# A change to a kernel

A Trainium2 kernel in Tile for eight cores. Each change is traced through the code before it is run; then its result is given, and at the end why.

## The inputs

From the reference program:

~~~python
kernel_name = 'mk_decoder_postln_d1_seqx_r4_79042a'
~~~

The reference program's inputs, by name, type and shape, before any split over the cores:

~~~text
x: bfloat16 [2, 512, 1024]
ctx_4096: bfloat16 [2, 1024, 1024]
L0_attn_attn_qkvw: bfloat16 [1024, 3072]
L0_attn_attn_qkvb: bfloat16 [3072]
L0_attn_attn_ow: bfloat16 [1024, 1024]
L0_attn_attn_ob: bfloat16 [1024]
L0_xattn_x1_scale: bfloat16 [1]
L0_xattn_x1_zp: bfloat16 [1]
L0_xattn_x2_scale: bfloat16 [1]
L0_xattn_x2_zp: bfloat16 [1]
L0_ffn_W_base: bfloat16 [1024, 1024]
L0_ffn_b_base: bfloat16 [1024]
L0_ffn_W_router: bfloat16 [8, 1024]
L0_ffn_A: bfloat16 [8, 16, 1024]
L0_ffn_B: bfloat16 [8, 1024, 16]
~~~

## The kernel

This version passes the check below. Parts that the changes do not touch are left out, as marked.

~~~python
import random
import concourse.bass as bass
from concourse import mybir
from concourse.libnrt import PhysicalAddress, get_dma_mask_from_physical, logical_to_physical_core_id
from concourse.masks import make_identity
from concourse.kernels.custom_comms.mesh import (
    tile_mesh_allgather_device,
    tile_mesh_alltoall_device,
)
ALL = ("core_a", "core_b", "hbm")
GROUPS = [list(range(8))]
def input_shard_spec():
    return {
        "x": ("core_a", None, None),
        "ctx_4096": ("core_a", None, None),
        "L0_ffn_W_base": (ALL, None),
        "L0_ffn_A": (None, None, ALL),
        "L0_ffn_B": (None, ALL, None),
    }
dt = mybir.dt
A = mybir.AluOpType
F = mybir.ActivationFunctionType
AX = mybir.AxisListType
E = mybir.EngineType
BF, F32 = dt.bfloat16, dt.float32
HD = 32
SM = 1.0 / 32.0**0.5
NORM2_MAX = 420.0
class Plan:
    def __init__(self, free, switch=0.1):
        self.free = free
        self.switch = switch
        self.ops = []
    def add(self, eng, cost, fn, *deps, lag=None, tail=0.0, at=0.0, mode="full"):
        ends = mode if isinstance(mode, tuple) else (mode, mode)
        self.ops.append(dict(eng=eng, cost=cost, fn=fn, deps=deps, lag=lag, tail=tail, at=at, out=[], mode=ends))
        n = len(self.ops) - 1
        for d in deps:
            self.ops[d]["out"].append(n)
        return n
    def lag(self, a, b):
        if a["lag"] is not None:
            return a["lag"]
        if a["eng"] == "pe":
            return 0.0 if b["eng"] == "pe" else 0.2
        return 0.14
    def prepare(self):
        ops = self.ops
        for o in reversed(ops):
            o["path"] = o["cost"] + max([self.lag(o, ops[n]) + ops[n]["path"] for n in o["out"]] + [o["tail"]])
            o["wait"] = [(d, self.lag(ops[d], o)) for d in o["deps"]]
    def place(self, noise):
        ops = self.ops
        busy = {e: [] for e in self.free}
        starts = [0.0] * len(ops)
        ends = [0.0] * len(ops)
        prio = [0.0] * len(ops)
        for n in reversed(range(len(ops))):
            prio[n] = max([ops[n]["path"] + noise[n]] + [prio[k] + 1e-6 for k in ops[n]["out"]])
        for n in sorted(range(len(ops)), key=lambda n: -prio[n]):
            o = ops[n]
            start = max(o["at"], self.free[o["eng"]])
            for d, lag in o["wait"]:
                start = max(start, ends[d] + lag)
            cost, slots = o["cost"], busy[o["eng"]]
            where = len(slots)
            for i, (a, b) in enumerate(slots):
                if start + cost <= a:
                    where = i
                    break
                if b > start:
                    start = b
            starts[n], ends[n] = start, start + cost
            slots.insert(where, (start, ends[n]))
        return starts
    def timed(self, starts):
        ops = self.ops
        order = sorted(range(len(ops)), key=lambda n: (starts[n], -ops[n]["cost"], n))
        free = dict(self.free)
        real = [0.0] * len(ops)
        ends = [0.0] * len(ops)
        mode = "full"
        last = 0.0
        for n in order:
            o = ops[n]
            start = max(o["at"], free[o["eng"]])
            for d, lag in o["wait"]:
                start = max(start, ends[d] + lag)
            end = start + o["cost"]
            if o["eng"] == "pe":
                if o["mode"][0] != mode:
                    end += self.switch
                mode = o["mode"][1]
            real[n], ends[n] = start, end
            free[o["eng"]] = end
            last = max(last, end + o["tail"])
        return last, sum(real) / len(real), order, real, ends
    def improve(self, seed, tries):
        ops, rng = self.ops, random.Random(seed)
        noise = [0.0] * len(ops)
        best = self.timed(self.place(noise))
        for _ in range(tries):
            scale = rng.choice((0.1, 0.4, 1.0))
            share = rng.choice((0.03, 0.1, 0.3))
            new = [x + rng.uniform(-scale, scale) if rng.random() < share else x for x in noise]
            got = self.timed(self.place(new))
            if got[:2] <= best[:2]:
                best, noise = got, new
        for _ in range(3 * tries):
            scale = rng.choice((0.2, 0.6, 1.5))
            share = rng.choice((0.01, 0.03, 0.1))
            starts = [x + rng.uniform(-scale, scale) if rng.random() < share else x for x in best[3]]
            for n, o in enumerate(ops):
                for d in o["deps"]:
                    if starts[n] <= starts[d]:
                        starts[n] = starts[d] + 1e-6
            got = self.timed(starts)
            if got[:2] <= best[:2]:
                best = got
        return best
    def run(self, filler=None, tries=0, seeds=1):
        self.prepare()
        best = min((self.improve(seed, tries) for seed in range(seeds)), key=lambda got: got[:2])
        last = self.free["pe"]
        for n in best[2]:
            o = self.ops[n]
            if o["eng"] == "pe":
                if filler:
                    filler(best[3][n] - last)
                last = best[4][n]
            o["fn"]()
def kernel(tc, ins, outs):
    nc = tc.nc
    out = outs[0]
    x = ins["x"][0]
    with (
        tc.sbuf_pool(name="c", bufs=1) as cp,
        tc.sbuf_pool(name="st", bufs=2) as sp,
        tc.sbuf_pool(name="s1", bufs=1) as s1,
        tc.psum_pool(name="misc", bufs=1) as pm,
    ):
        pool_s = tc.psum_pool(name="big", bufs=3)
        pb = pool_s.__enter__()
        pc = [None]
        pid = nc.partition_id()
        own = pid % 4
        bat4 = (pid // 4) * 4
        def T(shape, dtype, name):
            return cp.tile(shape, dtype, name=name)
        nc.scalar.preload_act_table_set("natural_log_exp_and_others")
        wz = T([128, 512], BF, "wz")
        nc.vector.memset(wz[:], 0.0)
        w = T([128, 8, 3, 256], BF, "w")
        qw = ins["L0_attn_attn_qkvw"].rearrange("(k p) (t c) -> p k t c", p=128, t=3)
        xT = T([128, 8, 512], BF, "xT")
        def load_w(eng, t, h):
            k4 = slice(h * 4, h * 4 + 4)
            eng.dma_start(out=w[:, k4, t, :], in_=qw[:, k4, t, bass.ds(own * 256, 256)])
        def load_xT(c, n=2, eng=nc.sync):
            eng.dma_start_transpose(out=xT[:, c : c + n, :], in_=x[:, c * 128 : (c + n) * 128])
        for h in range(2):
            for t in range(2):
                load_w(nc.scalar, t, h)
        qb = T([4, 128], BF, "qb")
        qbr = ins["L0_attn_attn_qkvb"].rearrange("(t g p) -> t g p", t=3, g=8)
        for t in range(2):
            nc.scalar.dma_start(out=qb[2 * t : 2 * t + 2, :], in_=qbr[t, bass.ds(own * 2, 2), :])
        sc = T([128, 4], BF, "sc")
        load_xT(0, 3)
        load_xT(3, 3)
        load_xT(6, 1)
        load_xT(7, 1)
        nc.sync.dma_start(out=w[:, :, 2, :], in_=qw[:, :, 2, bass.ds(own * 256, 256)])
        vb = T([128, 256], BF, "vb")
        nc.sync.dma_start(
            out=vb[:],
            in_=ins["L0_attn_attn_qkvb"]
            .rearrange("(o t c) -> o t c", o=1, t=3)[:, 2, bass.ds(own * 256, 256)]
            .to_broadcast([128, 256]),
        )
        for i, n in enumerate(("x1_scale", "x1_zp", "x2_scale", "x2_zp")):
            nc.sync.dma_start(
                out=sc[:, i : i + 1],
                in_=ins["L0_xattn_" + n].rearrange("(o c) -> o c", o=1).to_broadcast([128, 1]),
            )
        GW = [T([128, 8, 256], BF, f"GW{i}") for i in range(4)]
        GAB = T([128, 8, 256], BF, "GAB")
        gs = T([128, 1280], BF, "gs")
        nc.sync.dma_start_transpose(
            out=gs[:, 0:1024].rearrange("p (k o) -> p k o", k=8), in_=ins["L0_ffn_W_base"][:, :]
        )
        ident = T([128, 128], BF, "ident")
        make_identity(nc, ident[:])
        ow = T([128, 8, 1024], BF, "ow")
        owr = ins["L0_attn_attn_ow"].rearrange("(k p) n -> p k n", p=128)
        ctx = T([128, 8, 1024], BF, "ctx")
        cr = ins["ctx_4096"][0].rearrange("(k p) n -> p k n", p=128)
        b8 = T([128, 2, 128], BF, "b8")
        nc.gpsimd.memset(b8[:], 0.0)
        am = T([128, 128], BF, "am")
        bm = T([128, 8, 16], BF, "bm")
        wr = T([8, 1024], BF, "wr")
        for k in range(0, 8, 2):
            nc.sync.dma_start(out=ctx[:, k : k + 2], in_=cr[:, k : k + 2])
        nc.sync.dma_start(out=am[:], in_=ins["L0_ffn_A"].rearrange("e r d -> (e r) d"))
        nc.sync.dma_start(out=wr[:], in_=ins["L0_ffn_W_router"][:, :])
        nc.sync.dma_start(out=bm[:], in_=ins["L0_ffn_B"].rearrange("e o r -> o e r"))
        nc.sync.dma_start(out=b8[0:8, 0, :], in_=ins["L0_attn_attn_ob"].rearrange("(j c) -> j c", j=8))
        nc.sync.dma_start(out=b8[0:8, 1, :], in_=ins["L0_ffn_b_base"].rearrange("(j c) -> j c", j=8))
        for k in range(0, 8, 2):
            nc.sync.dma_start(out=ow[:, k : k + 2], in_=owr[:, k : k + 2])
        mean = T([128, 128], BF, "mean")
        nc.vector.memset(mean[:], 1.0 / 1024.0)
        sel = T([128, 8, 64], BF, "sel")
        hsel = T([128, 4], BF, "hsel")
        nc.vector.memset(hsel[:], 0.0)
        for h in range(4):
            nc.vector.memset(hsel[h * 32 : h * 32 + 32, h : h + 1], 1.0)
        onef = T([128, 1], F32, "onef")
        nc.vector.memset(onef[:], 1.0)
        va = T([128, 4, 8, 33], BF, "va")
        nc.vector.memset(va[:, :, :, 32:33], 1.0)
        ya = [
            ctx[:, 4 * u : 4 * u + 4].rearrange("p k n -> p (k n)").rearrange("p (r f) -> p r f", r=8) for u in range(2)
        ]
        qbf = T([128, 2, 2], F32, "qbf")
        scf = T([128, 4], F32, "scf")
        inv = T([128, 4], F32, "inv")
        ss = T([128, 6], F32, "ss")
        nc.vector.memset(ss[:, 5:6], 1e-5)
        def scale_constants():
            nc.vector.tensor_copy(out=scf[:], in_=sc[:])
            nc.vector.reciprocal(out=inv[:], in_=scf[:])
            nc.vector.tensor_tensor(out=ss[:, 0:1], in0=inv[:, 0:1], in1=inv[:, 2:3], op=A.mult)
            nc.vector.tensor_scalar(
                out=ss[:, 1:2], in0=ss[:, 0:1], scalar1=ss[:, 0:1], scalar2=1e-5, op0=A.mult, op1=A.mult
            )
            nc.vector.tensor_scalar(out=ss[:, 2:3], in0=scf[:, 1:2], scalar1=-1.0, scalar2=None, op0=A.mult)
            nc.vector.tensor_scalar(out=ss[:, 3:4], in0=scf[:, 3:4], scalar1=-1.0, scalar2=None, op0=A.mult)
        qT = T([128, 2, 512], BF, "qT")
        kT = T([128, 2, 512], BF, "kT")
        qk = (qT, kT)
        def proj_qk(g):
            if g:
                ps = [pm.tile([128, 512], F32, name=n)[:] for n in ("m0", "m1")]
            else:
                ps = [pb.tile([128, 512], F32, name="S")[:] for _ in range(2)]
            def evacuate_q():
                for u in range(2):
                    nc.vector.tensor_scalar(
                        out=qT[:, g, u * 256 : u * 256 + 256].rearrange("p (i t) -> p i t", i=4),
                        in0=ps[0].rearrange("p (i u t) -> p u i t", u=2, i=4)[:, u],
                        scalar1=qbf[:, 0, g : g + 1],
                        scalar2=None,
                        op0=A.add,
                    )
            order = [(kt, t) for kt in range(8) for t in range(2)]
            if g:
                order.sort(key=lambda n: n[1])
            for kt, t in order:
                nc.tensor.matmul(
                    ps[t],
                    lhsT=w[:, kt, t, g * 128 : g * 128 + 128],
                    rhs=xT[:, kt, :],
                    start=kt == 0,
                    stop=kt == 7,
                )
                if g and kt == 7 and t == 0:
                    evacuate_q()
                yield
            if not g:
                evacuate_q()
            for h in range(2):
                c = slice(h * 256, h * 256 + 256)
                if g == 0:
                    nc.scalar.activation(
                        out=kT[:, g, c], in_=ps[1][:, c], func=F.Identity, bias=qbf[:, 1, g : g + 1]
                    )
                else:
                    nc.vector.tensor_scalar(
                        out=kT[:, g, c], in0=ps[1][:, c], scalar1=qbf[:, 1, g : g + 1], scalar2=None, op0=A.add
                    )
        def proj_v(jp):
            ps = pm.tile([128, 2, 256], F32, name=("m0", "m1")[jp])
            for jj in range(2):
                j = jp * 2 + jj
                for kt in range(8):
                    nc.tensor.matmul(
                        ps[:, jj, :],
                        lhsT=xT[:, kt, j * 128 : j * 128 + 128],
                        rhs=w[:, kt, 2, :],
                        start=kt == 0,
                        stop=kt == 7,
                    )
                    if kt % 2:
                        yield
            nc.vector.tensor_tensor(
                out=va[:, jp * 2 : jp * 2 + 2, :, 0:32],
                in0=ps[:].rearrange("p j (h d) -> p j h d", h=8),
                in1=vb[:].rearrange("p (h d) -> p h d", h=8).unsqueeze(1).to_broadcast([128, 2, 8, 32]),
                op=A.add,
            )
        pT = [T([128, 8, 4, 256], BF, f"pT{u}") for u in range(2)]
        cn = [T([128, 2, 2, 4, 32], BF, f"cn{u}") for u in range(2)]
        def queries(g, u):
            return qT[:, g, u * 256 : u * 256 + 256]
        def scores(u, g):
            for jp in range(2):
                S = [pb.tile([128, 2, 2, 256], F32, name="S") for _ in range(2)]
                for jj in range(2):
                    for h in range(4):
                        j = jp * 2 + jj
                        r = slice(h * 32, h * 32 + 32)
                        nc.tensor.matmul(
                            S[h // 2][:, h % 2, jj, :],
                            lhsT=kT[r, g, j * 128 : j * 128 + 128],
                            rhs=queries(g, u)[r],
                            start=True,
                            stop=True,
                        )
                for hp in range(2):
                    h0 = g * 4 + hp * 2
                    nc.scalar.activation(
                        out=pT[u][:, h0 : h0 + 2, jp * 2 : jp * 2 + 2, :], in_=S[hp][:], func=F.Exp, scale=SM
                    )
                yield
        def pv(u, g):
            pt = pm.tile([128, 2, 4, 33], F32, name=("m0", "m1")[g])
            n = 0
            for jp in range(2):
                for hp in range(2):
                    for hh in range(2):
                        for jj in range(2):
                            for qc in range(2):
                                h = hp * 2 + hh
                                j = jp * 2 + jj
                                nc.tensor.matmul(
                                    pt[:, qc, h, :],
                                    lhsT=pT[u][:, g * 4 + h, j, qc * 128 : qc * 128 + 128],
                                    rhs=va[:, j, g * 4 + h, :],
                                    start=n == 0,
                                    stop=j == 3,
                                    skip_group_check=True,
                                )
                                n += 1
                    if hp:
                        yield
            rd = sp.tile([128, 2, 4, 1], F32, name="rd")
            nc.vector.reciprocal(out=rd[:], in_=pt[:, :, :, 32:33])
            nc.vector.tensor_tensor(
                out=cn[u][:, g], in0=pt[:, :, :, 0:32], in1=rd[:].to_broadcast([128, 2, 4, 32]), op=A.mult
            )
        def safe_attention(u):
            for g in range(2):
                for h in range(4):
                    for qc in range(2):
                        r = slice(h * 32, h * 32 + 32)
                        S = pc[0].tile([128, 512], F32, name="c10")
                        nc.tensor.matmul(
                            S[:], lhsT=queries(g, u)[r, qc * 128 : qc * 128 + 128], rhs=kT[r, g, :], start=True, stop=True
                        )
                        mx = sp.tile([128, 1], F32, name="fmx")
                        nc.vector.reduce_max(out=mx[:], in_=S[:], axis=AX.X)
                        nc.vector.tensor_scalar(out=mx[:], in0=mx[:], scalar1=-SM, scalar2=None, op0=A.mult)
                        p = sp.tile([128, 4, 128], BF, name="fp")
# ... lines 366 to 368 left out
                        tp = pc[0].tile([128, 4, 128], BF, name="c00")
                        for j in range(4):
                            nc.tensor.transpose(tp[:, j, :], p[:, j, :], ident[:])
                        fT = sp.tile([128, 4, 128], BF, name="fT")
                        nc.vector.tensor_copy(out=fT[:], in_=tp[:])
                        pt = pc[0].tile([128, 33], F32, name="s0")
                        for j in range(4):
                            nc.tensor.matmul(
                                pt[:], lhsT=fT[:, j, :], rhs=va[:, j, g * 4 + h, :], start=j == 0, stop=j == 3
                            )
                        rd = sp.tile([128, 1], F32, name="frd")
# ... lines 380 to 388 left out
        def pack_transpose(u):
            tp = pm.tile([128, 2, 2, 128], BF, name=("m1", "m0")[u])
            for g in range(2):
                for qc in range(2):
                    nc.tensor.transpose(tp[:, g, qc, :], cn[u][:, g, qc].rearrange("p h d -> p (h d)"), ident[:])
            return tp
        def pack_copy(u, tp):
            nc.vector.tensor_copy(
                out=cc_src[u][:, bass.ds(bat4, 4), 0:128].rearrange("p s (g t) -> p s g t", g=2),
                in_=tp[:].rearrange("p g c (i t) -> p (c i) g t", i=2),
            )
        def pack(u):
            pack_copy(u, pack_transpose(u))
        def exchange_send(u, cc=None):
            if cc is None:
                tile_mesh_alltoall_device(tc, cc_dst[u][:], cc_src[u][:], replica_groups=GROUPS, stream="safe")
            else:
                n = cc.remote_dma_broadcast_einops(
                    cc_dst[u][:], cc_src[u][:], remote_sem=cc.sems[u], rearrange="R P S F -> S P R F"
                )
                cc.wait_inc(cc.sems[u], n, acquire=[cc_dst[u][:]])
        def exchange_recv(u, eng):
            eng.tensor_copy(
                out=cT[u][:].rearrange("p (s g) t -> p s g t", g=2),
                in_=cc_dst[u][:, bass.ds(bat4, 4), 0:128].rearrange("p s (g t) -> p s g t", g=2),
            )
        def gather(cc, sem, dst, src):
            n = cc.remote_dma_broadcast_einops(dst, src, remote_sem=cc.sems[sem], repeat="R p f -> S p R f")
            cc.wait_inc(cc.sems[sem], n, acquire=[dst])
# ... lines 418 to 423 left out
                def phys(r):
                    return PhysicalAddress.from_phys(logical_to_physical_core_id(base + r, node), node_id=node)
# ... lines 426 to 448 left out
        def bank_pair(u, shape=(128, 4, 64)):
            return [pc[0].tile(list(shape), F32, name=f"c{u}{h}") for h in range(2)]
        def small(u):
            return pc[0].tile([128, 512], F32, name=f"s{u}")
        def add_means(mp, x):
            for k in range(8):
                nc.tensor.matmul(
                    mp,
                    lhsT=q2m[:, k : k + 1].to_broadcast([128, 128]),
                    rhs=x[:, k, :],
                    start=k == 0,
                    stop=k == 7,
                    skip_group_check=True,
                )
        def chain(P, u, src, q2_ready=(), m_ready=(), w_ready=(), ab_ready=(), b_ready=()):
            D = {}
            us = slice(u * 64, u * 64 + 64)
            mm = nc.tensor.matmul
            act, dve, pe = "act", "dve", "pe"
            def open_o():
                D["po"] = bank_pair(u)
            def resid_o(h):
                po = D["po"]
                for jj in range(4):
                    mm(
                        po[h][:, jj, :],
                        lhsT=ident[:],
                        rhs=xo[:, h * 4 + jj, us],
                        start=jj == 0,
                        stop=False,
                        skip_group_check=True,
                    )
                mm(po[h][:], lhsT=b8[:, 0, :], rhs=sel[:, H4[h], :], start=False, stop=False, skip_group_check=True)
            def weights(ps, wt, x, h, kts, last):
                for kt in kts:
                    for jj in range(4):
                        j = h * 4 + jj
                        mm(
                            ps[h][:, jj, :],
                            lhsT=wt[:, kt, j * 128 : j * 128 + 128],
                            rhs=x[:, kt, :],
                            start=last is None and kt == 0 and jj == 0,
                            stop=kt == last,
                            skip_group_check=True,
                        )
            rs = []
            for h in range(2):
                def f(h=h):
                    if h == 0:
                        open_o()
                    resid_o(h)
                rs.append(P.add(pe, 0.27, f, *rs))
            xp = s1.tile([128, 2, 8, 64], BF, name=f"xp{u}")
# ... lines 502 to 520 left out
            def stats():
                D["st"] = small(u)[:, 0:128].rearrange("p (a t) -> p a t", a=2)
                for kt in range(8):
                    mm(D["st"], lhsT=mean[:], rhs=xp[:, :, kt, :], start=kt == 0, stop=kt == 7)
            st = P.add(pe, 0.53, stats, *mom, prev, lag=0.2)
            m = s1.tile([128, 64], F32, name=f"m{u}")
            v = s1.tile([128, 64], F32, name=f"vr{u}")
            r = s1.tile([128, 64], F32, name=f"r{u}")
            t = s1.tile([128, 8, 64], F32, name=f"t{u}")
            y1 = s1.tile([128, 8, 64], F32, name=f"v{u}")
            q1u = s1.tile([128, 8, 64], dt.uint8, name=f"q1u{u}")
            q1 = s1.tile([128, 8, 64], BF, name=f"q1{u}")
            x1 = s1.tile([128, 8, 64], BF, name=f"x1{u}")
            x2 = s1.tile([128, 8, 64], BF, name=f"x2{u}")
            x2b = s1.tile([128, 8, 64], BF, name=f"x2b{u}")
            rb = r[:].unsqueeze(1).to_broadcast([128, 4, 64])
            mb = m[:].unsqueeze(1).to_broadcast([128, 4, 64])
            ms = P.add(act, 0.1, lambda: nc.scalar.activation(out=v[:], in_=D["st"][:, 0, :], func=F.Square), st)
            mc = P.add(act, 0.1, lambda: nc.scalar.copy(out=m[:], in_=D["st"][:, 0, :]), st)
# ... lines 540 to 581 left out
            def means():
                D["sm"] = small(u)
                add_means(D["sm"][:, 0:64], q1)
            def x_part(h, k):
                if h == 0 and k == 0:
                    D["px"] = bank_pair(u)
                weights(D["px"], q2, q1, h, range(k * 4, k * 4 + 4), None)
            def x_resid(h):
                for jj in range(4):
                    mm(
                        D["px"][h][:, jj, :],
                        lhsT=ident[:],
                        rhs=x1[:, h * 4 + jj, :],
                        start=False,
                        stop=True,
                        skip_group_check=True,
                    )
# ... lines 599 to 604 left out
            mz = s1.tile([128, 64], F32, name=f"mb{u}")
            xq = s1.tile([128, 8, 64], BF, name=f"xq{u}")
            mb2 = mz[:].unsqueeze(1).to_broadcast([128, 4, 64])
            mc = P.add(act, 0.1, lambda: nc.scalar.copy(out=mz[:], in_=D["sm"][:, 0:64]), me)
            var = ()
# ... lines 610 to 623 left out
                def vsum(h=h):
                    for kt in range(4 * h, 4 * h + 4):
                        mm(D["sm"][:, 64:128], lhsT=mean[:], rhs=xq[:, kt, :], start=kt == 0, stop=kt == 7)
# ... lines 627 to 643 left out
            def piece(j):
                return D["pf"][j // 2 % 2][j // 4 * 64 : j // 4 * 64 + 64, j % 2 * 128 : j % 2 * 128 + 128]
            def logits():
                D["lp"] = pm.tile([64, 8], F32, name="m1")
                for kt in range(8):
                    mm(D["lp"][:], lhsT=x2[:, kt, :], rhs=wrT[:, kt, :], start=kt == 0, stop=kt == 7)
            def lora_in():
                D["s3"] = small(u)
                for kt in range(8):
                    mm(D["s3"][:, 192:256], lhsT=GAB[:, kt, 0:128], rhs=x2[:, kt, :], start=kt == 0, stop=kt == 7)
            def resid(c):
                for j in (0, 4, 1, 5, 2, 6, 3, 7):
                    if j // 2 % 2 == c:
                        mm(piece(j), lhsT=x2b[:, j, :], rhs=ident[:], start=False, stop=False, skip_group_check=True)
            def ffn(c, kts):
                if c == 0 and kts[0] == 0:
# ... lines 660 to 671 left out
            def lora_out(c):
                for h in range(2):
                    mm(
                        D["pf"][c][h * 64 : h * 64 + 64, :],
                        lhsT=hw[:],
                        rhs=GAB[:, 4 * h + 2 * c : 4 * h + 2 * c + 2, 128:256],
                        start=False,
                        stop=True,
                        skip_group_check=True,
                    )
            xb = P.add(
                "pool",
                1.1,
                lambda: nc.gpsimd.tensor_tensor(
                    out=x2b[:], in0=x2[:], in1=bT[:].unsqueeze(2).to_broadcast([128, 8, 64]), op=A.add
                ),
                *x2s,
# ... lines 689 to 705 left out
            phs = s1.tile([128, 64], F32, name=f"phs{u}")
            m8 = s1.tile([64, 8], F32, name=f"m8{u}")
            nm = s1.tile([64, 1], F32, name=f"nm{u}")
            ex_ = s1.tile([64, 8], F32, name=f"ex{u}")
            cm = s1.tile([64, 8], F32, name=f"cm{u}")
            sm = s1.tile([64, 1], F32, name=f"sm{u}")
            rs_ = s1.tile([64, 1], F32, name=f"rs{u}")
            cmx = s1.tile([128, 8, 16], BF, name=f"cmx{u}")
            nc.gpsimd.memset(cmx[64:128], 0.0)
            hw = s1.tile([128, 64], BF, name=f"hw{u}")
# ... lines 716 to 735 left out
            n = P.add(
                dve,
                0.2,
                lambda: nc.vector.tensor_scalar(
                    out=cmx[0:64],
                    in0=cm[:].unsqueeze(2).to_broadcast([64, 8, 16]),
                    scalar1=rs_[:],
                    scalar2=None,
# ... lines 744 to 747 left out
            def expand():
                for h in range(2):
                    hs = slice(64 * h, 64 * h + 64)
                    mm(
                        D["s3"][hs, 256:320],
                        lhsT=cmx[:].rearrange("p e r -> p (e r)")[:, hs],
                        rhs=ident[:, 0:64],
                        start=True,
                        stop=True,
                        skip_group_check=True,
                    )
# ... lines 759 to 767 left out
            bn = s1.tile([128, 2, 6], F32, name=f"bn{u}")
            mv = s1.tile([128, 2], F32, name=f"mv{u}")
            m2 = s1.tile([128, 2], F32, name=f"m2{u}")
            lv = s1.tile([128, 1], F32, name=f"lv{u}")
            r3 = s1.tile([128, 1], F32, name=f"r3{u}")
            zc = s1.tile([128, 256], F32, name=f"zc{u}")
            nb = s1.tile([128, 1], F32, name=f"nb{u}")
            y = s1.tile([128, 512], BF, name=f"y{u}")
# ... lines 776 to 789 left out
            def pair_means():
                for h in range(2):
                    hs = slice(64 * h, 64 * h + 64)
                    mm(
                        D["s3"][hs, 320:322],
                        lhsT=pair[:, hs],
                        rhs=mv[:],
                        start=True,
                        stop=True,
                        skip_group_check=True,
                    )
            n = P.add(pe, 0.15, pair_means, n, lag=0.2, mode="half")
            e2 = P.add(dve, 0.07, lambda: nc.vector.tensor_copy(out=m2[:], in_=D["s3"][:, 320:322]), n)
            n = P.add(
                dve,
                0.13,
                lambda: nc.vector.scalar_tensor_tensor(
                    out=lv[:], in0=m2[:, 0:1], scalar=m2[:, 0:1], in1=m2[:, 1:2], op0=A.mult, op1=A.subtract
                ),
                e2,
            )
            if u:
                n1 = P.add(
                    dve,
                    0.39,
                    lambda: nc.vector.tensor_scalar(
                        out=zc[:], in0=D["pf"][0][:], scalar1=m2[:, 0:1], scalar2=None, op0=A.subtract
                    ),
                    e2,
                )
            n = P.add(
                act, 0.2, lambda: nc.scalar.activation(out=lv[:], in_=lv[:], func=F.Ln, bias=ss[:, 5:6], scale=-1.0), n
            )
            n = P.add(act, 0.1, lambda: nc.scalar.activation(out=r3[:], in_=lv[:], func=F.Exp, scale=-0.5), n)
            if not u:
                n1 = P.add(
                    dve,
                    0.13,
                    lambda: nc.vector.tensor_scalar(
                        out=nb[:], in0=m2[:, 0:1], scalar1=r3[:], scalar2=-1.0, op0=A.mult, op1=A.mult
                    ),
                    n,
                )
            def scaled(c):
                return lambda: nc.vector.tensor_scalar(
                    out=y[:, c * 256 : c * 256 + 256],
                    in0=D["pf"][c][:],
                    scalar1=m2[:, 0:1],
                    scalar2=r3[:],
                    op0=A.subtract,
                    op1=A.mult,
                )
            if u:
                y0 = P.add(
                    dve,
                    0.27,
                    lambda: nc.vector.tensor_scalar(
                        out=y[:, 0:256], in0=zc[:], scalar1=r3[:], scalar2=None, op0=A.mult
                    ),
                    n,
                    n1,
                )
                y1_ = P.add(dve, 0.45, scaled(1), y0, lag=-0.3)
            else:
                y0 = P.add(dve, 0.45, scaled(0), n, e2)
                y1_ = P.add(
                    act,
                    0.45,
                    lambda: nc.scalar.activation(
                        out=y[:, 256:512], in_=D["pf"][1][:], func=F.Identity, scale=r3[:], bias=nb[:]
                    ),
                    n1,
                )
            return y0, y1_
        orr = out.rearrange("b (i u t) f -> u t (b i) f", i=4, u=2)
        def store(u, h, c, r, src, eng=nc.sync):
            o = h.start * 8 + c.start
            eng.dma_start(out=orr[u][:, r, o : o + c.stop - c.start], in_=src)
        def run(gen):
            for _ in gen:
                pass
        sq = T([128, 2, 2, 512], BF, "sq")
        def squares(g, eng=nc.vector):
            for t in range(2):
                eng.tensor_tensor(out=sq[:, t, g], in0=qk[t][:, g], in1=qk[t][:, g], op=A.mult)
        def bound_check():
            n2 = pb.tile([128, 64], F32, name="S")
            for n in range(16):
                t, g, j = n // 8, n // 4 % 2, n % 4
                nc.tensor.matmul(
                    n2[:, n * 4 : n * 4 + 4],
                    lhsT=sq[:, t, g, j * 128 : j * 128 + 128],
                    rhs=hsel[:],
                    start=True,
                    stop=True,
                )
            big = T([128, 64], F32, "bigc")
            cnt = T([128, 1], F32, "cnt")
            nc.vector.tensor_scalar(
                out=big[:], in0=n2[:], scalar1=NORM2_MAX, scalar2=None, op0=A.is_gt, op1=A.add, accum_out=cnt[:]
            )
            nc.vector.tensor_copy(out=cc_src[1][:, :, 128:129], in_=cnt[:].unsqueeze(1).to_broadcast([128, 8, 1]))
        def quantise(k):
            nc.gpsimd.tensor_scalar(
                out=cu[:, k], in0=ctx[:, k], scalar1=inv[:, 2:3], scalar2=scf[:, 3:4], op0=A.mult, op1=A.add
            )
        def unbias(k):
            acc = q2s[:, k : k + 1]
            if k < 5:
                nc.vector.tensor_scalar(
                    out=q2[:, k], in0=cu[:, k], scalar1=ss[:, 3:4], scalar2=None, op0=A.add, op1=A.add, accum_out=acc
                )
            else:
                nc.scalar.activation(out=q2[:, k], in_=cu[:, k], func=F.Identity, bias=ss[:, 3:4], accum_out=acc)
        def share_transpose():
            tp = pm.tile([128, 3, 128], BF, name="m1")
            nc.tensor.transpose(tp[:, 0, :], am[:], ident[:])
            nc.tensor.transpose(tp[:, 2, 64:72], b8[0:8, 1, :], ident[0:8, 0:8])
            nc.tensor.transpose(tp[:, 1, :], bm[:].rearrange("o e r -> o (e r)"), ident[:])
            for k in range(8):
                nc.tensor.transpose(tp[:, 2, k * 8 : k * 8 + 8], wr[:, k * 128 : k * 128 + 128], ident[0:8, 0:8])
            return tp
        def share_copy(tp):
            nc.vector.tensor_copy(out=gs[:, 1024:1152], in_=tp[:, 0, :])
            nc.vector.tensor_scalar(out=gs[:, 1152:1280], in0=tp[:, 1, :], scalar1=2.0, scalar2=None, op0=A.mult)
            nc.vector.tensor_copy(out=bT[:], in_=tp[:, 2, 64:72])
            nc.vector.tensor_copy(out=wrT[:].rearrange("p k e -> p (k e)"), in_=tp[:, 2, 0:64])
        q2 = T([128, 8, 1024], BF, "q2")
        cu = T([128, 8, 1024], dt.uint8, "cu")
        q2s = T([128, 8], F32, "q2s")
        q2m = T([128, 8], dt.float16, "q2m")
        wrT = T([128, 8, 8], BF, "wrT")
        xo = T([128, 8, 128], BF, "xo")
        bT = T([128, 8], BF, "bT")
        with tc.manual_schedule(engines={E.PE, E.Pool, E.DVE, E.Activation}):
            wu = pb.tile([128, 512], F32, name="S")
            for _ in range(8):
                nc.tensor.matmul(wu[:], lhsT=wz[:, 0:128], rhs=wz[:], start=True, stop=True)
            def drain(gen, n):
                for _ in range(n):
                    next(gen, None)
            first = proj_qk(0)
            drain(first, 14)
            tp = pm.tile([128, 2, 2], BF, name="m1")
            nc.tensor.transpose(tp[:].rearrange("p t g -> p (t g)"), qb[:], ident[0:4, 0:4])
            nc.vector.tensor_copy(out=qbf[:], in_=tp[:])
            run(first)
            c1 = tc.collective(
                replica_groups=GROUPS,
                shared_outs=[cc_dst[0][:], cc_dst[1][:], GAB[:], *(g[:] for g in GW)],
                sems=7,
            )
            cc = c1.__enter__()
            def warm(n):
                t = pm.tile([128, 512], F32, name="m0")
                for _ in range(n):
                    nc.tensor.matmul(t[:], lhsT=ident[:], rhs=wz[:], start=True, stop=True)
            quads = [scores(0, 0), scores(1, 0), scores(0, 1), scores(1, 1)]
            qk1, v0, v1 = proj_qk(1), proj_v(0), proj_v(1)
            drain(qk1, 3)
            next(quads[0])
            nc.vector.tensor_copy(out=sel[:], in_=ident[:, 0:8].unsqueeze(2).to_broadcast([128, 8, 64]))
            nc.vector.tensor_copy(out=xo[:], in_=xT[:, :, bass.ds(own * 128, 128)])
            pair = T([128, 128], F32, "pair")
            for i in range(2):
                for k in range(2):
                    nc.vector.tensor_scalar(
                        out=pair[i * 64 : i * 64 + 64, k * 64 : k * 64 + 64],
                        in0=ident[i * 64 : i * 64 + 64, i * 64 : i * 64 + 64],
                        scalar1=0.5,
                        scalar2=None,
                        op0=A.mult,
                    )
            scale_constants()
            squares(0)
            for k in range(5):
                quantise(k)
            drain(qk1, 5)
            next(quads[0])
            drain(qk1, 5)
            next(quads[1])
            drain(qk1, 4)
            drain(v0, 2)
            unbias(0)
            next(quads[1])
            drain(v0, 5)
            unbias(1)
            next(quads[2])
            drain(v0, 2)
            unbias(2)
            drain(v1, 4)
            next(quads[2])
            drain(v1, 5)
            squares(1, nc.gpsimd)
            for k in (5, 6, 7):
                quantise(k)
            p00, p01 = pv(0, 0), pv(0, 1)
            next(p00)
            next(quads[3])
            run(p00)
            run(p01)
            next(quads[3])
            p10, p11 = pv(1, 0), pv(1, 1)
            drain(p10, 1)
            pack(0)
            exchange_send(0, cc)
            run(p10)
            bound_check()
            run(p11)
            nc.scalar.activation(out=ss[:, 4:5], in_=inv[:, 0:1], func=F.Ln)
            pool_s.__exit__(None, None, None)
            pool_c = tc.psum_pool(name="chain", bufs=1, reuse_waits="tile")
            pc[0] = pool_c.__enter__()
            P = Plan({"pe": 26.94, "act": 26.64, "dve": 27.7, "pool": 27.5})
            box = {}
            u3 = P.add("dve", 1.2, lambda: unbias(3))
            un = [u3, P.add("dve", 1.2, lambda: unbias(4))]
            un += [P.add("act", 1.14, lambda k=k: unbias(k)) for k in (5, 6, 7)]
            rm = P.add(
                "dve",
                0.07,
                lambda: nc.vector.tensor_scalar(out=q2m[:], in0=q2s[:], scalar1=1.0 / 1024.0, scalar2=None, op0=A.mult),
                *un,
            )
            rv = P.add("dve", 0.2, lambda: exchange_recv(0, nc.vector), tail=30)
            def pack_a():
                box["tp"] = pack_transpose(1)
            pk = P.add("pe", 0.27, pack_a, at=27.87, tail=30)
            pk = P.add("dve", 0.33, lambda: pack_copy(1, box["tp"]), pk, tail=30)
            sw = P.add("pool", 1.4, lambda: exchange_send(1, cc), pk, tail=28)
            sw = P.add("dve", 0.2, lambda: exchange_recv(1, nc.vector), sw, tail=26)
            sh = P.add("pe", 0.55, lambda: box.update(sh=share_transpose()), sw)
            sh = P.add("dve", 0.43, lambda: share_copy(box["sh"]), sh)
            gw = []
            for i in range(4):
                gw.append(
                    P.add(
                        "pool",
                        0.1,
                        lambda i=i: gather(cc, 3 + i, GW[i][:], gs[:, 256 * i : 256 * i + 256]),
                        sw,
                        lag=3.0 + 1.36 * i,
                        tail=20 - i,
                    )
                )
            gab = P.add("pool", 0.1, lambda: gather(cc, 2, GAB[:], gs[:, 1024:1280]), sh, *gw[-1:], lag=3.0, tail=16)
            def next_block():
                c1.__exit__(None, None, None)
                box["c2"] = tc.collective(replica_groups=GROUPS, shared_outs=ya, sems=8)
                box["cc"] = box["c2"].__enter__()
            nb_ = P.add("pool", 0.5, next_block, gab)
            def count():
                nc.vector.reduce_sum(out=fsum[:], in_=cc_dst[1][:, :, 128], axis=AX.X)
            def total():
                box["tot"] = pm.tile([1, 1], F32, name="m1")
                nc.tensor.matmul(box["tot"][:], lhsT=fsum[:], rhs=onef[:], start=True, stop=True)
            fsum = T([128, 1], F32, "fsum")
            flag = T([1, 1], dt.int32, "flag")
            fl = P.add("dve", 0.1, count, sw, sh)
            fl = P.add("pe", 0.1, total, fl)
            fl = P.add("dve", 0.1, lambda: nc.vector.tensor_copy(out=flag[:], in_=box["tot"][:]), fl)
            out_a = chain(P, 0, (rv,), un, (rm,), gw, (gab,), (sh,))
            out_b = chain(P, 1, (sw,), un, (rm,), gw, (gab,), (sh,))
            def send(u):
                send_first(box["cc"], u)
            sa = P.add("pool", 1.0, lambda: send(0), *out_a, nb_, tail=10.6)
            P.add("pool", 1.0, lambda: send(1), *out_b, sa, tail=7)
            P.run(lambda gap: warm(int((gap - 0.2) / 0.263)) if gap > 0.5 else None, tries=2500, seeds=12)
            box["c2"].__exit__(None, None, None)
            bad = nc.values_load(flag[:], min_val=0, max_val=1 << 20)
        with tc.If(bad > 0):
            for u in range(2):
                safe_attention(u)
                pack(u)
                exchange_send(u)
                exchange_recv(u, nc.vector)
                P = Plan({"pe": 0, "act": 0, "dve": 0, "pool": 0})
                chain(P, u, ())
                P.run()
                tile_mesh_allgather_device(
                    tc, ya[u], ys[u], "R p f -> S p R f", replica_groups=GROUPS, stream="safe"
                )
                for h in range(2):
                    hs = slice(64 * h, 64 * h + 64)
                    store(u, hs, slice(0, 512), slice(0, 8), ya[u][hs])
        pool_c.__exit__(None, None, None)
~~~

## The check

Each version is built for the chip and then run in the instruction-level simulator with its race detector on. The run must end, and the outputs must be finite and agree with the reference within bounds. A version can fail by a data race, a semaphore race, a deadlock, NaN or inf, wrong values, a read of memory that it has not written, or a refusal by the build. The simulator fills memory that was never written with NaN and refuses most reads of bytes that still belong to an earlier tile. Tile gives a tile its slot at its first write; tiles of one tag take their slots in the order in which the code first writes them, while other ready work may be reordered; a deadlock over slots is found when the kernel is built.

## Change 1, to the kernel above

~~~diff
--- before.py
+++ after.py
@@ -156,39 +156,34 @@
         def load_w(eng, t, h):
             k4 = slice(h * 4, h * 4 + 4)
             eng.dma_start(out=w[:, k4, t, :], in_=qw[:, k4, t, bass.ds(own * 256, 256)])
-        def load_xT(c, n=2, eng=nc.sync):
-            eng.dma_start_transpose(out=xT[:, c : c + n, :], in_=x[:, c * 128 : (c + n) * 128])
+        def load_xT(c, n):
+            nc.sync.dma_start_transpose(out=xT[:, c : c + n, :], in_=x[:, c * 128 : (c + n) * 128])
         for h in range(2):
             for t in range(2):
                 load_w(nc.scalar, t, h)
         qb = T([4, 128], BF, "qb")
-        qbr = ins["L0_attn_attn_qkvb"].rearrange("(t g p) -> t g p", t=3, g=8)
-        for t in range(2):
-            nc.scalar.dma_start(out=qb[2 * t : 2 * t + 2, :], in_=qbr[t, bass.ds(own * 2, 2), :])
+        qkvb = ins["L0_attn_attn_qkvb"]
+        nc.scalar.dma_start(
+            out=qb[:].rearrange("(t g) p -> t g p", t=2),
+            in_=qkvb.rearrange("(t g p) -> t g p", t=3, g=8)[0:2, bass.ds(own * 2, 2), :],
+        )
+        for c, n in ((0, 3), (3, 3), (6, 1), (7, 1)):
+            load_xT(c, n)
         sc = T([128, 4], BF, "sc")
-        load_xT(0, 3)
-        load_xT(3, 3)
-        load_xT(6, 1)
-        load_xT(7, 1)
+        for i, n in enumerate(("x1_scale", "x1_zp", "x2_scale", "x2_zp")):
+            nc.sync.dma_start(
+                out=sc[:, i : i + 1],
+                in_=ins["L0_xattn_" + n].rearrange("(o c) -> o c", o=1).to_broadcast([128, 1]),
+            )
         nc.sync.dma_start(out=w[:, :, 2, :], in_=qw[:, :, 2, bass.ds(own * 256, 256)])
         vb = T([128, 256], BF, "vb")
         nc.sync.dma_start(
             out=vb[:],
-            in_=ins["L0_attn_attn_qkvb"]
-            .rearrange("(o t c) -> o t c", o=1, t=3)[:, 2, bass.ds(own * 256, 256)]
-            .to_broadcast([128, 256]),
+            in_=qkvb.rearrange("(o t c) -> o t c", o=1, t=3)[:, 2, bass.ds(own * 256, 256)].to_broadcast([128, 256]),
         )
-        for i, n in enumerate(("x1_scale", "x1_zp", "x2_scale", "x2_zp")):
-            nc.sync.dma_start(
-                out=sc[:, i : i + 1],
-                in_=ins["L0_xattn_" + n].rearrange("(o c) -> o c", o=1).to_broadcast([128, 1]),
-            )
         GW = [T([128, 8, 256], BF, f"GW{i}") for i in range(4)]
         GAB = T([128, 8, 256], BF, "GAB")
         gs = T([128, 1280], BF, "gs")
-        nc.sync.dma_start_transpose(
-            out=gs[:, 0:1024].rearrange("p (k o) -> p k o", k=8), in_=ins["L0_ffn_W_base"][:, :]
-        )
         ident = T([128, 128], BF, "ident")
         make_identity(nc, ident[:])
         ow = T([128, 8, 1024], BF, "ow")
@@ -202,6 +197,9 @@
         wr = T([8, 1024], BF, "wr")
         for k in range(0, 8, 2):
             nc.sync.dma_start(out=ctx[:, k : k + 2], in_=cr[:, k : k + 2])
+        nc.sync.dma_start_transpose(
+            out=gs[:, 0:1024].rearrange("p (k o) -> p k o", k=8), in_=ins["L0_ffn_W_base"][:, :]
+        )
         nc.sync.dma_start(out=am[:], in_=ins["L0_ffn_A"].rearrange("e r d -> (e r) d"))
         nc.sync.dma_start(out=wr[:], in_=ins["L0_ffn_W_router"][:, :])
         nc.sync.dma_start(out=bm[:], in_=ins["L0_ffn_B"].rearrange("e o r -> o e r"))
~~~

### Trace

1. The diff in order:
   - `load_xT(c, n)` loses its defaults and always uses `nc.sync`. It touches `xT`.
   - The two `qb` loads on `nc.scalar` become one, with `out=qb[:].rearrange("(t g) p -> t g p", t=2)` and a source of shape [2, 2, 128]. It touches the four partitions of `qb`.
   - The four `load_xT` calls become a loop over `((0, 3), (3, 3), (6, 1), (7, 1))`.
   - The four `sc` loads move ahead of the load of `w[:, :, 2, :]`.
   - `vb` reads through the new name `qkvb`.
   - The transposing load of `gs[:, 0:1024]` moves from before `ident` to after the four `ctx` loads.
   - No pool tag, tile shape, PSUM bank or hand-held semaphore changes.

2. `load_xT`. The old calls gave n = 3, 3, 1, 1 and the default queue `nc.sync`. The new trips give (0,3): chunks 0..2 from x columns 0..383; (3,3): chunks 3..5 from columns 384..767; (6,1): columns 768..895; (7,1): columns 896..1023. All eight chunks of `xT` are covered once, with the same four transfers as before. No printed caller uses the dropped defaults. Identical.

3. `qb`, source side. `qkvb` has 3·8·128 = 3072 elements. `[0:2, bass.ds(own * 2, 2), :]` has t step 1024 count 2, g step 128 count 2, p step 1 count 128. For own = 0 the rows start at 0, 128, 1024, 1152; for own = 3 at 768, 896, 1792, 1920. The old loop read `qbr[t, bass.ds(own * 2, 2), :]`, which gives the same four rows. The source is right, and its first two dims do not merge, since 2·128 is not 1024.

4. `qb`, destination side. `qb` is `T([4, 128], BF, "qb")`: 4 partitions, 256 bytes each. The old destination `qb[2 * t : 2 * t + 2, :]` had dim 0 as two consecutive partitions and dim 1 as 128 elements, so all partition movement was in dim 0. The new one has dim 0 = t, stepping 2 partitions, count 2; dim 1 = g, stepping 1 partition, count 2; dim 2 = 128 elements. Does a DMA reach partitions 1 and 3 through dim 1? The Trainium skill's DMA page (DMA: Bandwidth & Descriptors) states that for an SBUF-side pattern whose non-leading dim steps whole partitions the descriptor generator takes the partition from dim 0 only and applies later steps inside that partition's row: the kernel builds and runs but the data lands in unrelated bytes.

   By hand under that rule: (t=0, g=0) goes to partition 0, bytes 0..255 of `qb`. (t=0, g=1) goes to partition 0 at one row further, bytes 256..511, past the end of the row. (t=1, g=0) goes to partition 2, bytes 0..255. (t=1, g=1) goes to partition 2, bytes 256..511. Partitions 1 and 3 of `qb` get nothing.

   Could the pair (t, g) fold back to one dim of step one partition, count 4? The transfer's source cannot fold likewise (step 3), and the printed shapes give no reason for a fold. The exemption in that rule is for a destination walked through a shape register; the only dynamic term here is the offset `own * 2` on the DRAM side, so it does not apply.

5. Who reads those bytes? `nc.tensor.transpose(tp[:].rearrange("p t g -> p (t g)"), qb[:], ident[0:4, 0:4])` reads all four partitions of `qb`. No other printed line writes `qb`; there is no memset. Rows 1 and 3 are then never-written SBUF, which the simulator holds as NaN. The transposed columns go by `tensor_copy` into `qbf`, which is the bias of `qT` and `kT` for g = 1 (row 1 is q, g=1; row 3 is k, g=1). The stray 256 bytes also fall on whatever follows `qb` in partitions 0 and 2. The first thing met is the out-of-row access or the NaN of rows 1 and 3, both before any output.

6. `sc` order. `sc` is declared just before its four loads, and its reader `scale_constants()` runs on the Vector engine much later with Tile's waits. Each load writes one column `sc[:, i : i + 1]`, broadcast from one DRAM element; sources are unchanged. Going ahead of `w[:, :, 2, :]` changes time only. The readers of `w[:, kt, 2, :]` in `proj_v` are ordered by Tile's dependency on that tile.

7. `vb` reads the third part, `[:, 2, bass.ds(own * 256, 256)]`, by the same expression through `qkvb`, bound above it. Closed.

8. The `gs` transpose, moved. `gs[:, 0:1024]` is first read by `gather(cc, 3 + i, GW[i][:], gs[:, 256 * i : 256 * i + 256])`, far later, and `share_copy` writes only columns 1024..1279. Could the transpose now be in flight with remote writes? It stays on `nc.sync`, the queue of the `xT` transposes, so there is still one transposing stream, and Tile serializes transposes against collectives and remote sends. It is traced before the `c1` block opens. `W_base` and the `ctx` tile share no bytes with it. It only starts after the `ctx` loads are issued.

9. Space: no tile is added and none grows. Lines left out (ffn, safe_attention, send_first) touch none of the changed loads as far as printed names show.

10. Weighing. Every reordering closes. The one change of substance is the merged `qb` load, whose destination steps partitions in its second dim, against a rule stated for exactly that form. If honoured, it leaves rows 1 and 3 of `qb` unwritten on every schedule, read by the transpose. A builder that refuses the pattern would give H; a simulator that follows flat indexing would let it pass. The forecast is a read of unwritten memory or an access past the tile's row.

Verdict before the run: it reads memory that it has not written, or goes out of bounds (chance of passing: 45 in 100).

### Result

The version read memory that it had not written, or went out of bounds.

~~~text
concourse.bass_interp.WorkerFailure: Worker process crashed during simulation: 1 (exit code 1), 2 (exit code 1), 3 (exit code 1), 4 (exit code 1), 5 (exit code 1), 6 (exit code 1), 7 (exit code 1), 8 (exit code 1)
Worker 1 raised ValueError: qb_125: access pattern [[256, 2], [1, 256]] at element offset 0, with 2-byte elements, spans bytes [0, 512) of each partition, counted from the tensor's first byte there, but the tensor's bytes there are [0, 256). On trn2 a run past the end does not wrap into the next partition: it lands on whatever is allocated after the tensor in the same one. Keep the access inside the tensor, or allocate one tensor that covers the whole range
(The other workers' errors are in this exception's `raised`, and on stderr.)
~~~

## Trying a fix

Step 4 found this fault: dim 1 of the merged `qb` load steps partitions. The message's `[[256, 2], [1, 256]]` on `qb_125` is t stepping two rows of 128 elements, then g and p run together as 256 elements, 512 bytes where a row has 256.

~~~diff
--- before.py
+++ after.py
@@ -164,8 +164,7 @@
         qb = T([4, 128], BF, "qb")
         qkvb = ins["L0_attn_attn_qkvb"]
-        nc.scalar.dma_start(
-            out=qb[:].rearrange("(t g) p -> t g p", t=2),
-            in_=qkvb.rearrange("(t g p) -> t g p", t=3, g=8)[0:2, bass.ds(own * 2, 2), :],
-        )
+        qbr = qkvb.rearrange("(t g p) -> t g p", t=3, g=8)
+        for t in range(2):
+            nc.scalar.dma_start(out=qb[2 * t : 2 * t + 2, :], in_=qbr[t, bass.ds(own * 2, 2), :])
         for c, n in ((0, 3), (3, 3), (6, 1), (7, 1)):
             load_xT(c, n)
~~~

Each load now takes its two partitions of `qb` from dim 0 and 128 elements within the row, so all four rows are written before the transpose reads them. The other moves of the change stay: the `sc` loads, `vb` through `qkvb`, and the `gs` transpose after `ctx`. No tile is added. The remaining risk is a fault in that order that the crash hid, such as the moved transpose; Tile orders it, so the risk is small. Chance of passing: 93 in 100.

The patched version passed the check.

The pass confirms that the crash came from the merged `qb` load and that the rest of the change holds together with the patch; no run tested those moves one by one, and the patched version was not run on a chip. The patch cures the fault. It gives up one part of the change: the `qb` load is two DMAs again. The printed lines show no second place to mend.

## Why change 1 failed

The deciding rule is from the Trainium skill's DMA page: an SBUF-side DMA takes its partition from dim 0 alone. Before the change each trip of the `for t` loop covered one t, so g alone was dim 0 and `2 * t` was a start offset.

A chip would be harmed: the page reports that such a DMA builds, runs and mis-addresses on trn2, so the g = 1 biases would be wrong.

The trace in hindsight. Step 4 decided it: its hand-run addresses agree with the span in the message.

Step 5 left two first failures open, the access past the row or the read of rows 1 and 3. The result settles it as the access; the transpose's read was not the error raised. Step 10's doubts, a refusal by the build or flat indexing in the simulator, are settled too: the kernel built and the simulator raised. Step 4's question of a fold is answered: g joined with p, not with t.

The closings of steps 2, 6, 7 and 8 agree with the patched version, which keeps those loads as the change placed them and passes. Step 3's closing agrees too: the patched loads read the same four source rows, two for each t. Step 9 leans on left-out lines.

The chance of 45 in 100 was high for a destination that a stated rule names in exactly this form.

To carry over. When the SBUF side of a DMA, source or destination, is a view that splits the partition dim, check that dim 0 of the SBUF pattern carries all partition movement, and compare the later dims' span with the tile's bytes per partition. Only a destination walked through a shape register may step partitions in later dims.
